# A change to a kernel

A Trainium2 kernel in raw Bass. Each change is traced through the code before it is run; then its result is given, and at the end why.

## The inputs

From the reference program:

~~~python
kernel_name = 'mk_prb_d1_jaxref_r8_8e6943'
~~~

The reference program's inputs, by name, type and shape:

~~~text
L0_attn_x: float32 [2, 1024, 128]
L0_attn_wq: float32 [1024, 128]
L0_attn_w_kv_down: float32 [64, 128]
L0_attn_w_k_up: float32 [1024, 64]
L0_attn_w_v_up: float32 [1024, 64]
L0_attn_wo: float32 [128, 1024]
L0_ffn_gate_weight: float32 [16, 128]
L0_ffn_expert_up: float32 [16, 128, 64]
L0_ffn_expert_down: float32 [16, 64, 128]
L0_ffn_shared_up: float32 [128, 256]
L0_ffn_shared_down: float32 [256, 128]
~~~

## The kernel

This version passes the check below.

~~~python
from contextlib import ExitStack
import numpy as np
import concourse.bass as bass
from concourse import mybir
f32 = mybir.dt.float32
f32r = mybir.dt.float32r
bf16 = mybir.dt.bfloat16
ALU = mybir.AluOpType
ACT = mybir.ActivationFunctionType
AX = mybir.AxisListType
P = 128
B, S, D = 2, 1024, 128
HEADS, HD, LAT = 16, 64, 64
TILES = B * S // P
QB = S // P
QUADS = HEADS // 4
UNITS = B * QUADS
HALF = HD // 2
E, EI, SI = 16, 64, 256
CH = (E * EI + SI) // P
ECH = E * EI // P
GROUPS, TOPG, TOPK = 4, 2, 4
SCALING = 2.5
EPS = 1e-5
TB = 512
LONG, SHORT = [7, 6, 5, 4], [0, 1, 2, 3]
RING = 8
LAG = 4
SLOTS = LAG + 1
PAIRS = 2
GRPS = 4 * PAIRS * UNITS
FAST = 5
SLOW = 4
def unit_of(k):
    return k // 8
def pair_of(k):
    return k % 8 // 4
def blocks_of(k, r):
    return (LONG if r < 2 else SHORT)[k % 4] + 1
def ring_col(k, r):
    return k % RING * 4 + r
QW = S // 4
PIECES = 8
EARLY = [6, 5]
LATER = sum(EARLY)
def early_pieces(w, k):
    return [sum(EARLY[:w]) + k] if k < EARLY[w] else []
def pieces_at(k):
    return [k + LATER] if 0 <= k < PIECES * UNITS - LATER else []
def quarter(e):
    return slice(e % 4 * QW, e % 4 * QW + QW)
def rope_bank(e):
    return 6 + e % 2 if e < LATER else 7
PAD = E // 2
BLOCKS = B * S // TB
PASSES, PASS_CH, DOWN_LAG = B * S // (2 * TB), 2 * ECH, 2
STACK = 16 * 4
SWAPS = 16 * 16
def block_kernel(nc, x, wq, w_down, w_kup, w_vup, wo, gate, e_up, e_down, s_up, s_down,
                 c_rope, c_ident, c_mask, c_sel, c_lower, out):
    ctx = ExitStack()
    with ctx:
        def sb(name, shape, dt, into=ctx):
            return into.enter_context(nc.sbuf_tensor(name, shape, dt))
        def sem(name):
            return ctx.enter_context(nc.semaphore(name))
        acc = sb("acc", [P, TILES, P], f32)
        rope = sb("rope", [P, 2, S], f32)
        xT = sb("xT", [P, B * S], f32)
        lT = sb("lT", [P, B * S], f32r)
        wqT = sb("wqT", [P, 2 * QUADS, P], f32)
        wkT = sb("wkT", [P, 2 * QUADS, 2, P], f32r)
        lat = sb("lat", [P, TILES, LAT], f32)
        mix = sb("mix", [P, HEADS // 2, P], f32)
        ident = sb("ident", [P, P], f32)
        identb = sb("identb", [P, P], bf16)
        mask = sb("mask", [P, S], bf16)
        prod = sb("prod", [P, 2, 2, 2, QW], f32)
        negmax = sb("negmax", [P, 4 * RING], f32)
        den = sb("den", [P, 4 * RING], f32)
        rden = sb("rden", [P, 4 * RING], f32)
        roped0 = sb("roped0", [P, 2, 2, S], f32)
        qk = [sb(f"qk{p}", [P, 2, S], f32) for p in range(PAIRS)]
        first = ExitStack()
        with first:
            xn = sb("xn", [P, TILES, P], f32, first)
            wq_raw = sb("wq_raw", [P, 2 * QUADS, D], f32, first)
            wo_raw = sb("wo_raw", [P, HEADS // 2, P], f32, first)
        roped = [roped0, sb("roped1", [P, 2, 2, S], f32)]
        early = ExitStack()
        with early:
            hid_shared = sb("hid_shared", [P, 2, CH - ECH, TB], f32, early)
            shared_out = sb("shared_out", [P, TILES, P], f32, early)
            top8 = sb("top8", [P, TILES, 8], f32, early)
            prefix = sb("prefix", [P, 2, TILES, PAD + E], f32, early)
            wk_raw = sb("wk_raw", [P, 2 * QUADS, 2, LAT], f32, early)
            wv_raw = sb("wv_raw", [P, HEADS // 2, LAT], f32, early)
            woT = sb("woT", [P, HEADS // 2, P], f32, early)
            comb3 = sb("comb3", [P, TILES, P], bf16, early)
            sel_raw = sb("sel_raw", [P, ECH * P], f32, early)
            lower = sb("lower", [P, E, E], f32, early)
            mask_raw = sb("mask_raw", [P, P], f32, early)
            gate_raw = sb("gate_raw", [E, D], f32, early)
            tokenT = sb("tokenT", [P, LAT + E], f32, early)
            wd_raw = sb("wd_raw", [P, D], f32, early)
            wdT = sb("wdT", [P, P], f32, early)
            stats = sb("stats", [P, TILES, 6], f32, early)
            mv = sb("mv", [P, TILES, 2], f32, early)
            std = sb("std", [P, 4, TILES], f32, early)
            route = sb("route", [P, 8, TILES * E], f32, early)
            hid = sb("hid", [P, ECH, TB], f32, early)
            up = sb("up", [P, CH * P], f32, early)
            down = sb("down", [P, CH, P], f32, early)
            sel = sb("sel", [P, ECH, P], bf16, early)
            cT = sb("cT", [P, B * S], bf16, early)
        prob_l = [[sb(f"prob_l{s}{a}", [P, S], f32) for a in range(2)] for s in range(2)]
        prob_s = [[sb(f"prob_s{s}{a}", [P, TB], f32) for a in range(2)] for s in range(2)]
        zig = [sb(f"zig{s}", [P, 4, 2, 2, FAST, 32], f32) for s in range(2)]
        fastT = [sb(f"fastT{s}", [P, 4, 2, 2, FAST, 32], f32) for s in range(2)]
        slowT = [sb(f"slowT{s}", [P, 2, SLOW, P], f32) for s in range(SLOTS)]
        oT = [sb(f"oT{s}", [P, 2 * P], f32) for s in range(2)]
        scaled = [sb(f"scaled{s}", [P, 2, 2, P], f32) for s in range(2)]
        ps = ctx.enter_context(nc.psum_tensor("ps", [P, 8, TB], f32))
        def long_ps(a):
            return ps[:, 2 * a:2 * a + 2, :].rearrange("p a n -> p (a n)")
        def row_ps(k, r):
            width = blocks_of(k, r) * P
            return long_ps(r)[:, 0:width] if r < 2 else ps[:, r - 2, 0:width]
        def row_sb(k, r):
            return (prob_l if r < 2 else prob_s)[k % 2][r % 2][:, 0:blocks_of(k, r) * P]
        def slow_blocks(k):
            return [(0, kb) for kb in range(FAST, blocks_of(k, 0))] + [(2, kb) for kb in range(blocks_of(k, 2))]
        def halves(bank, t):
            return ps[:, bank, :].rearrange("p (g h t j) -> p t g h j", g=2, h=4, t=2)[:, t]
        def quad_rows(weights, t):
            return weights.rearrange("p (g t) (h j) -> p t g h j", t=2, h=4)[:, t]
        in_ident, in_consts, in_small, in_wq, in_wk, in_wv, in_rope, in_exp = map(
            sem, "in_ident in_consts in_small in_wq in_wk in_wv in_rope in_exp".split())
        in_x = [sem("in_x0"), sem("in_x1")]
        zeroed, ln_var, ln_std, ln_done, dve_own = map(sem, "zeroed ln_var ln_std ln_done dve_own".split())
        wk_twice, consts_cast, first_pe, first_act, first_dve = map(
            sem, "wk_twice consts_cast first_pe first_act first_dve".split())
        comb_done, combT_pe, combT_done = map(sem, "comb_done combT_pe combT_done".split())
        up_pe, silu_act, gated, down_pe, added, shared_up, shared_act, shared_down, shared_out_done = map(
            sem, "up_pe silu_act gated down_pe added shared_up shared_act shared_down shared_out_done".split())
        long_done, short_done, max_done, exp_done, rden_done = map(
            sem, "long_done short_done max_done exp_done rden_done".split())
        slow_pe, slow_act, zig_done, pv_done, o_done, proj_pe, scaled_done, ad_done = map(
            sem, "slow_pe slow_act zig_done pv_done o_done proj_pe scaled_done ad_done".split())
        rope_pe, rope_dve, rot_done, stored = map(sem, "rope_pe rope_dve rot_done stored".split())
        in_fast = [sem("in_fast0"), sem("in_fast1")]
        in_qk = [sem("in_qk0"), sem("in_qk1")]
        block = ctx.enter_context(nc.Block())
        @block.sync
        def _(sp):
            x_tiles = x.rearrange("b (i p) d -> p (b i) d", p=P)
            for half in range(2):
                tiles = slice(QB * half, QB * half + QB)
                sp.dma_start(acc[:, tiles, :], x_tiles[:, tiles, :]).then_inc(in_x[half], 16)
            sp.dma_start(wk_raw[:, :, 0, :], w_kup.rearrange("(c p) l -> p c l", p=P)).then_inc(in_wk, 16)
            sp.dma_start(lower[:], c_lower).then_inc(in_consts, 16)
            sp.dma_start(mask_raw[:], c_mask).then_inc(in_consts, 16)
            sp.dma_start(sel_raw[:], c_sel).then_inc(in_consts, 16)
            sp.dma_start(down[:, 0:ECH, :], e_down.rearrange("(c f) i h -> (f i) c h", f=2)).then_inc(in_exp, 16)
            sp.dma_start(down[:, ECH:, :], s_down.rearrange("(c p) h -> p c h", p=P)).then_inc(in_exp, 16)
            sp.dma_start(up[:, E * EI:], s_up).then_inc(in_exp, 16)
            sp.dma_start(up[:, 0:E * EI].rearrange("p (e i) -> p e i", i=EI),
                         e_up.rearrange("e h i -> h e i")).then_inc(in_exp, 16)
            sp.dma_start(rope[:], c_rope).then_inc(in_rope, 16)
            def stack(n, p):
                for a in range(2):
                    for t in range(2):
                        head, at = 2 * p + a, HD * a + HALF * t
                        sp.dma_start(qk[p][at:at + HALF, :, :],
                                     roped[n % 2][HALF * head:HALF * head + HALF, :, t, :]).then_inc(in_qk[p], 16)
            def exchange(j):
                s = j % 2
                sp.wait_ge(zig_done, 4 * j + 4)
                if j >= 2:
                    sp.wait_ge(pv_done, 2 * (j - 1))
                for turn_ in range(4):
                    for qi in range(4):
                        ki = (qi + turn_) % 4
                        sp.dma_start(fastT[s][32 * ki:32 * ki + 32, qi],
                                     zig[s][32 * qi:32 * qi + 32, ki]).then_inc(in_fast[s], 16)
            sp.wait_ge(rot_done, PIECES)
            for p in range(PAIRS):
                stack(0, p)
            out_tiles = out.rearrange("b (i p) d -> p (b i) d", p=P)
            for k in range(-1, GRPS):
                n = unit_of(k + 3)
                if (k + 3) % 8 == 0 and 1 <= n < UNITS:
                    sp.wait_ge(rot_done, PIECES * (n + 1))
                    stack(n, 0)
                n = unit_of(k + 1)
                if (k + 1) % 8 == 0 and 1 <= n < UNITS:
                    sp.wait_ge(short_done, 2 * 8 * n)
                    stack(n, 1)
                if k >= 0 and k % 2:
                    exchange(k // 2)
                if k == GRPS // 2 + LAG + 3:
                    sp.wait_ge(ad_done, GRPS)
                    sp.dma_start(out_tiles[:, 0:QB, :], acc[:, 0:QB, :]).then_inc(stored, 16)
            sp.wait_ge(ad_done, 2 * GRPS)
            sp.dma_start(out_tiles[:, QB:, :], acc[:, QB:, :]).then_inc(stored, 16)
            sp.wait_ge(stored, 32)
        @block.tensor
        def _(pe):
            def done(ins):
                ins.then_inc(first_pe, 1)
            pe.wait_ge(in_ident, 16)
            pe.wait_ge(in_small, 16 * 3)
            nc.tensor.transpose(ps[:, 0, 0:P], wd_raw[:], ident[:])
            done(nc.tensor.transpose(ps[:, 0, P:P + E], gate_raw[:], ident[0:E, 0:E]))
            pe.wait_ge(in_wq, 16)
            for half in range(2):
                for c in range(4):
                    last = nc.tensor.transpose(ps[:, 1 + half, c * P:(c + 1) * P], wq_raw[:, 4 * half + c, :], ident[:])
                done(last)
            pe.wait_ge(wk_twice, 1)
            for half in range(2):
                for c in range(4):
                    last = nc.tensor.transpose(ps[:, 3 + half, c * P:(c + 1) * P],
                                               wk_raw[:, 4 * half + c, :, :].rearrange("p a l -> p (a l)"), ident[:])
                done(last)
            for b, bank in enumerate((7, 0, 1, 2)):
                pe.wait_ge(ln_done, 4 * (b + 1))
                if b:
                    pe.wait_ge(first_act, b)
                for c in range(4):
                    last = nc.tensor.transpose(ps[:, bank, c * P:(c + 1) * P], xn[:, 4 * b + c, :], ident[:])
                done(last)
            pe.wait_ge(first_act, 9)
            pe.wait_ge(first_dve, 2)
            for i in range(TILES):
                last = nc.tensor.matmul(ps[:, 3 + i // 4, i % 4 * (LAT + E):(i % 4 + 1) * (LAT + E)],
                                        xT[:, i * P:(i + 1) * P], tokenT[:], start=True, stop=True)
            done(last)
            for c, bank in enumerate((7, 0, 1, 2)):
                done(nc.tensor.matmul(ps[:, bank, :], wdT[:], xT[:, c * TB:(c + 1) * TB], start=True, stop=True))
            pe.wait_ge(first_act, 11)
            pe.wait_ge(in_wv, 16 * 2)
            for half in range(2):
                for c in range(4):
                    last = nc.tensor.transpose(ps[:, 5 + half, c * P:(c + 1) * P], wo_raw[:, 4 * half + c, :], ident[:])
                done(last)
            for half in range(2):
                pe.wait_ge(first_act, 16 + half)
                for c in range(4):
                    for a in range(2):
                        rows = slice(HD * a, HD * a + HD)
                        last = nc.tensor.matmul(ps[rows, 3 + half, c * P:(c + 1) * P], wv_raw[rows, 4 * half + c, :],
                                                woT[rows, 4 * half + c, :], start=True, stop=True)
                done(last)
            def rotary(e):
                n, z = e // PIECES, e % PIECES
                tokens = bass.ds(n // QUADS * S + z % 4 * QW, QW)
                for t in range(2):
                    to = ps[:, rope_bank(e), t * QW:(t + 1) * QW]
                    w = 2 * (n % QUADS) + t
                    if z < 4:
                        last = nc.tensor.matmul(to, wqT[:, w, :], xT[:, tokens], start=True, stop=True)
                    else:
                        nc.tensor.matmul(to, wkT[:, w, 0, :], lT[:, tokens], start=True, stop=False)
                        last = nc.tensor.matmul(to, wkT[:, w, 1, :], lT[:, tokens], start=False, stop=True)
                last.then_inc(rope_pe, 1)
            pe.wait_ge(in_exp, 64)
            for b in range(BLOCKS + 1):
                for c in range(CH - ECH):
                    if b == BLOCKS:
                        break
                    if b == 0:
                        pe.wait_ge(first_act, 17)
                    else:
                        pe.wait_ge(shared_act, 2 * b + c - 1)
                    nc.tensor.matmul(ps[:, 5 + c, :], up[:, (ECH + c) * P:(ECH + c + 1) * P],
                                     xT[:, b * TB:(b + 1) * TB], start=True, stop=True).then_inc(shared_up, 1)
                if b == 0:
                    continue
                pe.wait_ge(shared_act, 2 * b)
                if b == BLOCKS:
                    pe.wait_ge(consts_cast, 3)
                    pe.wait_ge(comb_done, 1)
                    for i in range(TILES):
                        bank = ps[:, 5 + i // 8, :].bitcast(bf16)
                        last = nc.tensor.transpose(bank[:, i % 8 * P:(i % 8 + 1) * P], comb3[:, i, :], identb[:])
                    last.then_inc(combT_pe, 1)
                if b <= 2:
                    pe.wait_ge(first_act, 17 + b)
                else:
                    pe.wait_ge(shared_out_done, b - 2)
                for i in range(TB // P):
                    for c in range(CH - ECH):
                        last = nc.tensor.matmul(ps[:, 3 + (b - 1) % 2, i * P:(i + 1) * P],
                                                hid_shared[:, (b - 1) % 2, c, i * P:(i + 1) * P],
                                                down[:, ECH + c, :], start=(c == 0), stop=(c == CH - ECH - 1))
                last.then_inc(shared_down, 1)
            pe.wait_ge(first_dve, 6)
            pe.wait_ge(combT_done, 1)
            pe.wait_ge(shared_out_done, BLOCKS)
            def scores(k, r, chunk):
                p, width = pair_of(k), blocks_of(k, r) * P
                rows = slice(width - P, width)
                lo, hi = chunk * TB, min(chunk * TB + TB, width)
                ended = hi == width
                for a in range(2):
                    half = slice(HD * a, HD * a + HD)
                    to = long_ps(a)[:, lo:hi] if r == 0 else ps[:, a, lo:hi]
                    mm = nc.tensor.matmul(to, qk[p][half, 0, rows], qk[p][half, 1, lo:hi], start=True, stop=True)
                    if ended:
                        mm.then_inc(long_done if r == 0 else short_done, 1)
            def long_scores(k):
                if k:
                    pe.wait_ge(max_done, 4 * k)
                if k % 4 == 0:
                    pe.wait_ge(in_qk[pair_of(k)], STACK * (unit_of(k) + 1))
                for chunk in range(2):
                    scores(k, 0, chunk)
            def short_scores(k):
                pe.wait_ge(max_done, 4 * k + 2)
                scores(k, 2, 0)
            def turn_slow(k):
                pe.wait_ge(exp_done, 4 * k + 4)
                if k:
                    pe.wait_ge(slow_act, 2 * k)
                else:
                    pe.wait_ge(added, 2 * BLOCKS)
                for a in range(2):
                    for n, (r, kb) in enumerate(slow_blocks(k)):
                        last = nc.tensor.transpose(ps[:, 4 + a, n * P:(n + 1) * P],
                                                   row_sb(k, r + a)[:, kb * P:(kb + 1) * P], ident[:])
                    last.then_inc(slow_pe, 1)
            def products(k):
                s, first = k // 2 % 2, QB * (unit_of(k) // QUADS)
                pe.wait_ge(slow_act, 2 * k + 2)
                pe.wait_ge(in_fast[s], SWAPS * (k // 4 + 1))
                if k:
                    pe.wait_ge(scaled_done, 4 * k)
                turned = [(0, kb, None) for kb in range(FAST)] + [(r, kb, n) for n, (r, kb) in enumerate(slow_blocks(k))]
                for at, (r, kb, n) in enumerate(turned):
                    for a in range(2):
                        to = ps[HD * a:HD * a + HD, 6, (r // 2) * P:(r // 2 + 1) * P]
                        probs = fastT[s][:, :, k % 2, a, kb, :] if n is None else slowT[k % SLOTS][:, a, n, :]
                        last = nc.tensor.matmul(to, lat[:, first + kb, :], probs, start=(at == 0),
                                                stop=(at == len(turned) - 1))
                last.then_inc(pv_done, 1)
            def project(k):
                m0 = unit_of(k) % QUADS * 2 + pair_of(k)
                pe.wait_ge(o_done, k + 1)
                pe.wait_ge(rope_dve, min(k + LAG + 1 + LATER, PIECES * UNITS))
                for c in range(2):
                    for a in range(2):
                        half = slice(HD * a, HD * a + HD)
                        last = nc.tensor.matmul(ps[:, 7 - a, c * P:(c + 1) * P],
                                                oT[k % 2][half, c * P:(c + 1) * P], mix[half, m0, :],
                                                start=True, stop=True)
                        if c == 1:
                            last.then_inc(proj_pe, 1)
            for w in range(PASSES):
                for k in range(PASS_CH + DOWN_LAG):
                    if k < PASS_CH:
                        c = k % ECH
                        cols = bass.ds(w * (2 * TB) + k // ECH * TB, TB)
                        if k >= 2:
                            pe.wait_ge(gated, w * PASS_CH + k - 1)
                        elif w:
                            pe.wait_ge(gated, w * PASS_CH)
                        nc.tensor.matmul(ps[:, k % 2, :], up[:, c * P:(c + 1) * P], xT[:, cols],
                                         start=True, stop=True)
                        nc.tensor.matmul(ps[:, 2 + k % 2, :], sel[:, c, :], cT[:, cols],
                                         start=True, stop=True).then_inc(up_pe, 1)
                    if w == PASSES - 1 and k == PASS_CH:
                        pe.wait_ge(gated, PASSES * PASS_CH)
                        long_scores(0)
                    for e in early_pieces(w, k):
                        if e >= 2:
                            pe.wait_ge(rope_dve, e - 1)
                        rotary(e)
                    d = k - DOWN_LAG
                    if d >= 0:
                        c = d % ECH
                        pe.wait_ge(gated, w * PASS_CH + d + 1)
                        if d == 0:
                            pe.wait_ge(added, w * 2 + BLOCKS)
                        for i in range(TB // P):
                            last = nc.tensor.matmul(ps[:, 4 + d // ECH, i * P:(i + 1) * P],
                                                    hid[:, c, i * P:(i + 1) * P], down[:, c, :],
                                                    start=(c == 0 and i == 0), stop=(c == ECH - 1 and i == TB // P - 1))
                        last.then_inc(down_pe, 1)
            for k in range(-1, GRPS + LAG + 1):
                if 0 <= k and k + 1 < GRPS:
                    long_scores(k + 1)
                if k >= LAG + 1:
                    project(k - LAG - 1)
                if 0 <= k < GRPS:
                    turn_slow(k)
                for e in pieces_at(k):
                    if k >= LAG + 1:
                        pe.wait_ge(scaled_done, 4 * (k - LAG - 1) + 2)
                    pe.wait_ge(rope_dve, e)
                    rotary(e)
                if k + 1 < GRPS:
                    short_scores(k + 1)
                if LAG <= k < GRPS + LAG:
                    products(k - LAG)
        @block.scalar
        def _(act):
            def copy(dst, src, scale=1.0):
                return nc.scalar.activation(dst, src, ACT.Copy, scale=scale)
            def copied(ins):
                ins.then_inc(first_act, 1)
            def bank4(bank):
                return ps[:, bank, :].rearrange("p (c n) -> p c n", c=4)
            act.dma_start(ident[:], c_ident).then_inc(in_ident, 16)
            for half in range(2):
                act.dma_start(wd_raw[LAT * half:LAT * half + LAT, :], w_down).then_inc(in_small, 16)
            act.dma_start(gate_raw[:], gate).then_inc(in_small, 16)
            act.dma_start(wq_raw[:], wq.rearrange("(c p) d -> p c d", p=P)).then_inc(in_wq, 16)
            act.dma_start(wo_raw[:].rearrange("p c r -> p (c r)"), wo).then_inc(in_wv, 16)
            act.dma_start(wv_raw[:], w_vup.rearrange("(c p) l -> p c l", p=P)).then_inc(in_wv, 16)
            act.wait_ge(ln_var, 1)
            nc.scalar.activation(std[:, 1, :], std[:, 0, :], ACT.Sqrt).then_inc(ln_std, 1)
            act.wait_ge(first_pe, 1)
            copy(wdT[:], ps[:, 0, 0:P])
            copy(tokenT[:, 0:LAT], ps[:, 0, 0:LAT])
            copied(copy(tokenT[:, LAT:], ps[:, 0, P:P + E]))
            for half in range(2):
                act.wait_ge(first_pe, 2 + half)
                for t in range(2):
                    last = copy(quad_rows(wqT[:, 4 * half:4 * half + 4, :], t), halves(1 + half, t), HD ** -0.5)
                copied(last)
            for half in range(2):
                act.wait_ge(first_pe, 4 + half)
                for t in range(2):
                    last = copy(quad_rows(wkT[:, 4 * half:4 * half + 4, 0, :], t), halves(3 + half, t))
                copied(last)
            for b, bank in enumerate((7, 0, 1, 2)):
                act.wait_ge(first_pe, 6 + b)
                copied(copy(xT[:, b * TB:(b + 1) * TB], ps[:, bank, :]))
            by_token = ps[:, 3:7, 0:4 * (LAT + E)].rearrange("p b (i n) -> p b i n", i=4)
            act.wait_ge(first_pe, 10)
            copied(nc.scalar.activation(route[:, 0, :].rearrange("p (b i e) -> p b i e", b=4, i=4),
                                        by_token[:, :, :, LAT:], ACT.Exp, scale=-1.0))
            copied(copy(lat[:].rearrange("p (b i) l -> p b i l", i=4), by_token[:, :, :, 0:LAT]))
            for c, bank in enumerate((7, 0, 1, 2)):
                act.wait_ge(first_pe, 11 + c)
                copied(copy(lT[:, c * TB:(c + 1) * TB], ps[:, bank, :]))
            for half in range(2):
                act.wait_ge(first_pe, 15 + half)
                copied(copy(woT[:, 4 * half:4 * half + 4, :], bank4(5 + half)))
            for half in range(2):
                act.wait_ge(first_pe, 17 + half)
                copied(copy(mix[:, 4 * half:4 * half + 4, :], bank4(3 + half)))
            for b in range(BLOCKS + 1):
                for c in range(CH - ECH):
                    if b == BLOCKS:
                        break
                    act.wait_ge(shared_up, 2 * b + c + 1)
                    if b >= 2:
                        act.wait_ge(shared_down, b - 1)
                    nc.scalar.activation(hid_shared[:, b % 2, c, :], ps[:, 5 + c, :], ACT.Silu).then_inc(shared_act, 1)
                if b == BLOCKS:
                    act.wait_ge(combT_pe, 1)
                    for half in range(2):
                        last = copy(cT[:, half * S:(half + 1) * S], ps[:, 5 + half, :].bitcast(bf16))
                    last.then_inc(combT_done, 1)
                if b:
                    act.wait_ge(shared_down, b)
                    copy(shared_out[:, 4 * b - 4:4 * b, :], bank4(3 + (b - 1) % 2)).then_inc(shared_out_done, 1)
            for w in range(PASSES):
                for k in range(PASS_CH):
                    act.wait_ge(up_pe, w * PASS_CH + k + 1)
                    if w * PASS_CH + k >= ECH:
                        act.wait_ge(down_pe, w * PASS_CH + k - ECH + 1)
                    nc.scalar.activation(hid[:, k % ECH, :], ps[:, k % 2, :], ACT.Silu).then_inc(silu_act, 1)
            def copy_output(k):
                act.wait_ge(pv_done, k + 1)
                if k >= 2:
                    act.wait_ge(proj_pe, 2 * (k - 1))
                copy(oT[k % 2][:], ps[:, 6, 0:2 * P]).then_inc(o_done, 1)
            def scale_rows(k):
                act.wait_ge(rden_done, k + 1)
                if k >= 2:
                    act.wait_ge(ad_done, 2 * (k - 1))
                for a in range(2):
                    act.wait_ge(proj_pe, 2 * k + a + 1)
                    for c in range(2):
                        col = ring_col(k, 2 * c + a)
                        copy(scaled[k % 2][:, a, 1 - c, :], ps[:, 7 - a, c * P:(c + 1) * P],
                             rden[:, col:col + 1]).then_inc(scaled_done, 1)
            def softmax_exp(k, r):
                col = ring_col(k, r)
                act.wait_ge(max_done, 4 * k + r + 1)
                row = row_sb(k, r)
                nc.scalar.activation(row, row, ACT.Exp, bias=negmax[:, col:col + 1], scale=-1.0,
                                     accum_out=den[:, col:col + 1]).then_inc(exp_done, 1)
            def copy_slow(k, a):
                act.wait_ge(slow_pe, 2 * k + a + 1)
                if k >= SLOTS:
                    act.wait_ge(pv_done, k - SLOTS + 1)
                copy(slowT[k % SLOTS][:, a], ps[:, 4 + a, :].rearrange("p (c n) -> p c n", c=SLOW)).then_inc(slow_act, 1)
            for k in range(-1, GRPS + LAG + 1):
                if k >= LAG + 1:
                    scale_rows(k - LAG - 1)
                if k + 1 < GRPS:
                    softmax_exp(k + 1, 0)
                    softmax_exp(k + 1, 1)
                if 0 <= k < GRPS:
                    copy_slow(k, 0)
                    copy_slow(k, 1)
                if k + 1 < GRPS:
                    softmax_exp(k + 1, 2)
                    softmax_exp(k + 1, 3)
                if LAG <= k < GRPS + LAG:
                    copy_output(k - LAG)
        @block.vector
        def _(dve):
            own = [0]
            def then(ins):
                own[0] += 1
                ins.then_inc(dve_own, 1)
                dve.wait_ge(dve_own, own[0])
            for i in range(TILES):
                if i % QB == 0:
                    dve.wait_ge(in_x[i // QB], 16)
                last = nc.vector.bn_stats(stats[:, i, :], acc[:, i, :])
            then(last)
            for i in range(TILES):
                last = nc.vector.bn_aggr(mv[:, i, :], stats[:, i, :])
            then(last)
            nc.vector.tensor_scalar(std[:, 0, :], mv[:, :, 1], EPS, None, ALU.add).then_inc(ln_var, 1)
            dve.wait_ge(ln_std, 1)
            then(nc.vector.reciprocal(std[:, 2, :], std[:, 1, :]))
            then(nc.vector.tensor_tensor(std[:, 3, :], std[:, 0, :], std[:, 2, :], ALU.mult))
            then(nc.vector.tensor_tensor(std[:, 2, :], std[:, 1, :], std[:, 3, :], ALU.add))
            then(nc.vector.tensor_scalar(std[:, 3, :], std[:, 2, :], 0.5, None, ALU.mult))
            then(nc.vector.reciprocal(std[:, 0, :], std[:, 3, :]))
            for i in range(TILES):
                nc.vector.tensor_scalar(xn[:, i, :], acc[:, i, :], mv[:, i, 0:1], std[:, 0, i:i + 1],
                                        ALU.subtract, ALU.mult).then_inc(ln_done, 1)
            for half in range(2):
                dve.wait_ge(first_act, 4 + half)
                for t in range(2):
                    hi = quad_rows(wkT[:, 4 * half:4 * half + 4, 0, :].bitcast(f32), t)
                    last = nc.vector.tensor_tensor(quad_rows(wkT[:, 4 * half:4 * half + 4, 1, :], t),
                                                   halves(3 + half, t), hi, ALU.subtract)
                last.then_inc(first_dve, 1)
            def turn(e):
                if e >= 2:
                    dve.wait_ge(rot_done, e - 1)
                dve.wait_ge(rope_pe, e + 1)
                halves_ = ps[:, rope_bank(e), :].rearrange("p (t n) -> p t n", t=2)
                nc.vector.tensor_tensor(prod[:, e % 2], halves_.unsqueeze(2).broadcast_to([P, 2, 2, QW]),
                                        rope[:, :, quarter(e)].unsqueeze(1).broadcast_to([P, 2, 2, QW]),
                                        ALU.mult).then_inc(rope_dve, 1)
            dve.wait_ge(first_act, 10)
            G = TILES * GROUPS
            r_ = [route[:, n, :] for n in range(8)]
            then(nc.vector.tensor_scalar(r_[1], r_[0], 1.0, None, ALU.add))
            then(nc.vector.reciprocal(r_[2], r_[1]))
            four = r_[2].rearrange("p (g a b) -> p g a b", a=2, b=2)
            big, small = r_[3][:, 0:2 * G], r_[3][:, 2 * G:4 * G]
            nc.vector.tensor_tensor(big.rearrange("p (g a) -> p g a", a=2), four[:, :, :, 0], four[:, :, :, 1], ALU.max)
            then(nc.vector.tensor_tensor(small.rearrange("p (g a) -> p g a", a=2), four[:, :, :, 0], four[:, :, :, 1],
                                         ALU.min))
            b2, s2 = big.rearrange("p (g a) -> p g a", a=2), small.rearrange("p (g a) -> p g a", a=2)
            first, a1, a2, second = (r_[4][:, n * G:(n + 1) * G] for n in range(4))
            nc.vector.tensor_tensor(first, b2[:, :, 0], b2[:, :, 1], ALU.max)
            nc.vector.tensor_tensor(a1, b2[:, :, 0], b2[:, :, 1], ALU.min)
            then(nc.vector.tensor_tensor(a2, s2[:, :, 0], s2[:, :, 1], ALU.max))
            then(nc.vector.tensor_tensor(second, a1, a2, ALU.max))
            gsum, grank, gmask = (r_[5][:, n * G:(n + 1) * G] for n in range(3))
            then(nc.vector.tensor_tensor(gsum, first, second, ALU.add))
            def ranks(vals, n, over, ties, low_n, result):
                v = vals.rearrange("p (t e) -> p t e", e=n)
                other = v.unsqueeze(2).broadcast_to([P, TILES, n, n])
                this = v.unsqueeze(3).broadcast_to([P, TILES, n, n])
                nc.vector.tensor_tensor(over, other, this, ALU.is_gt)
                then(nc.vector.tensor_tensor(ties, other, this, ALU.is_equal))
                then(nc.vector.tensor_tensor(ties, ties, low_n.unsqueeze(1).broadcast_to([P, TILES, n, n]), ALU.mult))
                then(nc.vector.tensor_tensor(over, over, ties, ALU.add))
                then(nc.vector.tensor_reduce(result.rearrange("p (t e) -> p t e", e=n), over, AX.X, ALU.add))
            lower4 = lower[:, 0:GROUPS, 0:GROUPS]
            cmp4 = [r_[n].rearrange("p (t a b) -> p t a b", a=GROUPS, b=GROUPS) for n in (6, 7)]
            dve.wait_ge(in_consts, 16 * 3)
            ranks(gsum, GROUPS, cmp4[0], cmp4[1], lower4, grank)
            then(nc.vector.tensor_scalar(gmask, grank, float(TOPG), None, ALU.is_lt))
            masked = r_[1]
            then(nc.vector.tensor_tensor(masked.rearrange("p (g e) -> p g e", e=E // GROUPS),
                                         r_[2].rearrange("p (g e) -> p g e", e=E // GROUPS),
                                         gmask.unsqueeze(2).broadcast_to([P, G, E // GROUPS]), ALU.mult))
            by_tile = [r_[n].rearrange("p (t e) -> p t e", e=E) for n in range(8)]
            for i in range(TILES):
                last = nc.vector.max(top8[:, i, :], by_tile[1][:, i, :])
            then(last)
            fourth = top8[:, :, TOPK - 1:TOPK].broadcast_to([P, TILES, E])
            dve.wait_ge(zeroed, 1)
            nc.vector.tensor_tensor(by_tile[3], by_tile[1], fourth, ALU.is_gt)
            then(nc.vector.tensor_tensor(prefix[:, 0, :, PAD:], by_tile[1], fourth, ALU.is_equal))
            nc.vector.tensor_reduce(r_[7][:, 0:TILES], by_tile[3], AX.X, ALU.add)
            nc.vector.tensor_copy(by_tile[5], prefix[:, 0, :, PAD:])
            shift, at = 1, 0
            while shift < E:
                then(nc.vector.tensor_tensor(prefix[:, 1 - at, :, PAD:], prefix[:, at, :, PAD:],
                                             prefix[:, at, :, PAD - shift:PAD + E - shift], ALU.add))
                shift, at = 2 * shift, 1 - at
            then(nc.vector.tensor_tensor(by_tile[4], prefix[:, at, :, PAD:],
                                         r_[7][:, 0:TILES].unsqueeze(2).broadcast_to([P, TILES, E]), ALU.add))
            then(nc.vector.tensor_scalar(r_[6], r_[4], float(TOPK), None, ALU.is_le))
            then(nc.vector.tensor_tensor(r_[5], r_[5], r_[6], ALU.mult))
            then(nc.vector.tensor_tensor(r_[4], r_[5], r_[3], ALU.add))
            then(nc.vector.tensor_tensor(r_[5], r_[2], r_[4], ALU.mult))
            chosen = r_[5].rearrange("p (t e) -> p t e", e=E)
            then(nc.vector.tensor_reduce(r_[6][:, 0:TILES], chosen, AX.X, ALU.add))
            then(nc.vector.tensor_scalar(r_[6][:, TILES:2 * TILES], r_[6][:, 0:TILES], 1e-20, None, ALU.add))
            then(nc.vector.reciprocal(r_[6][:, 0:TILES], r_[6][:, TILES:2 * TILES]))
            then(nc.vector.tensor_tensor(r_[7].rearrange("p (t e) -> p t e", e=E), chosen,
                                         r_[6][:, 0:TILES].unsqueeze(2).broadcast_to([P, TILES, E]), ALU.mult))
            then(nc.vector.tensor_scalar(r_[0], r_[7], SCALING, None, ALU.mult))
            rest = r_[0]
            for part in range(3):
                to = comb3[:, :, 32 * part:32 * part + E]
                left = rest.rearrange("p (t e) -> p t e", e=E)
                if part == 2:
                    nc.vector.tensor_copy(to, left).then_inc(comb_done, 1)
                else:
                    then(nc.vector.tensor_copy(to, left))
                    nxt = r_[1 + part]
                    then(nc.vector.tensor_tensor(nxt.rearrange("p (t e) -> p t e", e=E), left, to, ALU.subtract))
                    rest = nxt
            def add_down(w, block_):
                dve.wait_ge(added, BLOCKS)
                dve.wait_ge(down_pe, w * PASS_CH + (block_ + 1) * ECH)
                rows = acc[:, bass.ds(w * (2 * TB // P) + block_ * (TB // P), TB // P), :]
                nc.vector.tensor_tensor(rows, rows, ps[:, 4 + block_, :].rearrange("p (c n) -> p c n", c=4),
                                        ALU.add).then_inc(added, 1)
            for c, bank in enumerate((7, 0, 1, 2)):
                dve.wait_ge(first_act, 12 + c)
                rows, cols = slice(LAT, 2 * LAT), slice(c * TB, (c + 1) * TB)
                nc.vector.tensor_tensor(lT[rows, cols], ps[rows, bank, :], lT[rows, cols].bitcast(f32),
                                        ALU.subtract).then_inc(first_dve, 1)
            dve.wait_ge(in_rope, 16)
            def row_max(k, r):
                col, width = ring_col(k, r), blocks_of(k, r) * P
                if r < 2:
                    dve.wait_ge(long_done, 2 * k + r + 1)
                else:
                    dve.wait_ge(short_done, 2 * k + r - 1)
                if k >= 2:
                    dve.wait_ge(slow_pe, 2 * (k - 1))
                nc.vector.tensor_tensor_reduce(row_sb(k, r), row_ps(k, r), mask[:, S - width:], -1.0, 3e38,
                                               ALU.add, ALU.min,
                                               accum_out=negmax[:, col:col + 1]).then_inc(max_done, 1)
            def reciprocals(k):
                cols = slice(ring_col(k, 0), ring_col(k, 0) + 4)
                dve.wait_ge(exp_done, 4 * k + 4)
                nc.vector.reciprocal(rden[:, cols], den[:, cols]).then_inc(rden_done, 1)
            def turn_fast(k, a):
                dve.wait_ge(exp_done, 4 * k + a + 1)
                if k >= 4:
                    dve.wait_ge(in_fast[k // 2 % 2], SWAPS * (k // 4))
                nc.vector.transpose(zig[k // 2 % 2][:, :, k % 2, a].rearrange("p c b n -> p b c n"),
                                    row_sb(k, a)[:, 0:FAST * P].rearrange("p (b c n) -> p b c n", b=FAST, c=4))\
                    .then_inc(zig_done, 1)
            for w in range(PASSES):
                for k in range(PASS_CH):
                    dve.wait_ge(silu_act, w * PASS_CH + k + 1)
                    nc.vector.tensor_tensor(hid[:, k % ECH, :], hid[:, k % ECH, :], ps[:, 2 + k % 2, :],
                                            ALU.mult).then_inc(gated, 1)
                    for e in early_pieces(w, k):
                        turn(e)
                    if k == ECH + DOWN_LAG:
                        add_down(w, 0)
                if w == PASSES - 1:
                    row_max(0, 0)
                    row_max(0, 1)
                add_down(w, 1)
            for k in range(-1, GRPS):
                if 0 <= k and k + 1 < GRPS:
                    row_max(k + 1, 0)
                    row_max(k + 1, 1)
                if k >= 0:
                    turn_fast(k, 0)
                    turn_fast(k, 1)
                if k + 1 < GRPS:
                    row_max(k + 1, 2)
                    row_max(k + 1, 3)
                if k >= 0:
                    reciprocals(k)
                for e in pieces_at(k):
                    turn(e)
        @block.gpsimd
        def _(pool):
            pool.wait_ge(in_wk, 16)
            nc.gpsimd.tensor_copy(wk_raw[:, :, 1, :], wk_raw[:, :, 0, :]).then_inc(wk_twice, 1)
            nc.gpsimd.memset(comb3[:], 0.0)
            nc.gpsimd.memset(prefix[:, :, :, 0:PAD], 0.0).then_inc(zeroed, 1)
            pool.wait_ge(in_ident, 16)
            nc.gpsimd.tensor_copy(identb[:], ident[:]).then_inc(consts_cast, 1)
            pool.wait_ge(in_consts, 16 * 3)
            nc.gpsimd.memset(mask[:, 0:S - P], 0.0)
            nc.gpsimd.tensor_copy(mask[:, S - P:], mask_raw[:]).then_inc(consts_cast, 1)
            nc.gpsimd.tensor_copy(sel[:].rearrange("p c n -> p (c n)"), sel_raw[:]).then_inc(consts_cast, 1)
            for b in range(BLOCKS):
                pool.wait_ge(shared_out_done, b + 1)
                rows = acc[:, 4 * b:4 * b + 4, :]
                nc.gpsimd.tensor_tensor(rows, rows, shared_out[:, 4 * b:4 * b + 4, :], ALU.add).then_inc(added, 1)
            def rotate(e):
                n, z = e // PIECES, e % PIECES
                pool.wait_ge(rope_dve, e + 1)
                if n >= 2 and z == 0:
                    for p in range(PAIRS):
                        pool.wait_ge(in_qk[p], STACK * (n - 1))
                x1, x2 = prod[:, e % 2, 0], prod[:, e % 2, 1]
                to = roped[n % 2][:, z // 4, :, quarter(e)]
                nc.gpsimd.tensor_tensor(to[:, 0, :], x1[:, 0, :], x2[:, 1, :], ALU.subtract)
                nc.gpsimd.tensor_tensor(to[:, 1, :], x2[:, 0, :], x1[:, 1, :], ALU.add).then_inc(rot_done, 1)
            def add_head(k, a):
                lower_i, gap = SHORT[k % 4], LONG[k % 4] - SHORT[k % 4]
                rows = acc[:, bass.ds(unit_of(k) // QUADS * QB + lower_i, 2, step=gap), :]
                if 2 * k + a:
                    pool.wait_ge(ad_done, 2 * k + a)
                pool.wait_ge(scaled_done, 4 * k + 2 * a + 2)
                nc.gpsimd.tensor_tensor(rows, rows, scaled[k % 2][:, a], ALU.add).then_inc(ad_done, 1)
            for e in range(LATER):
                rotate(e)
            pool.wait_ge(added, 2 * BLOCKS)
            for k in range(-1, GRPS + LAG + 1):
                if k >= LAG + 1:
                    add_head(k - LAG - 1, 0)
                    add_head(k - LAG - 1, 1)
                for e in pieces_at(k):
                    rotate(e)
def kernel(L0_attn_x, L0_attn_wq, L0_attn_w_kv_down, L0_attn_w_k_up, L0_attn_w_v_up, L0_attn_wo,
           L0_ffn_gate_weight, L0_ffn_expert_up, L0_ffn_expert_down, L0_ffn_shared_up, L0_ffn_shared_down):
    import concourse.bacc as bacc
    from concourse.bass_utils import run_bass_kernel_spmd
    inv_freq = (np.float32(1.0) / np.float32(10000.0) ** (np.arange(0, HD, 2, dtype=np.float32) / np.float32(HD)))
    angle = (np.arange(S, dtype=np.float32)[None, :] * inv_freq[:, None]).astype(np.float32)
    rope = np.stack([np.cos(angle), np.sin(angle)], 1).astype(np.float32)
    rope = np.ascontiguousarray(np.tile(rope, (4, 1, 1)))
    sel = np.zeros((P, ECH, P), np.float32)
    for part in range(3):
        for e in range(E):
            sel[32 * part + e, e // 2, EI * (e % 2):EI * (e % 2) + EI] = 1.0
    lower = np.ascontiguousarray(np.broadcast_to(np.tril(np.ones((E, E), np.float32), -1), (P, E, E)))
    arrays = {
        "x": L0_attn_x, "wq": L0_attn_wq, "w_down": L0_attn_w_kv_down, "w_kup": L0_attn_w_k_up,
        "w_vup": L0_attn_w_v_up, "wo": L0_attn_wo, "gate": L0_ffn_gate_weight, "e_up": L0_ffn_expert_up,
        "e_down": L0_ffn_expert_down, "s_up": L0_ffn_shared_up, "s_down": L0_ffn_shared_down,
        "c_rope": rope, "c_ident": np.eye(P, dtype=np.float32),
        "c_mask": np.triu(np.full((P, P), -1e30, np.float32), 1),
        "c_sel": sel.reshape(P, ECH * P), "c_lower": lower,
    }
    nc = bacc.Bacc("TRN2", target_bir_lowering=False, num_devices=1)
    args = []
    for name in list(arrays):
        a = np.ascontiguousarray(arrays[name])
        arrays[name] = a
        args.append(nc.dram_tensor(name, a.shape, mybir.dt.from_np(a.dtype), kind="ExternalInput").ap())
    args.append(nc.dram_tensor("out", (B, S, D), f32, kind="ExternalOutput").ap())
    block_kernel(nc, *args)
    r = run_bass_kernel_spmd(nc, [arrays], core_ids=[0])
    return r.results[0]["out"]
~~~

## The check

Each version is built for the chip and then run in the instruction-level simulator with its race detector on. The run must end, and the outputs must be finite and agree with the reference within bounds. A version can fail by a data race, a semaphore race, a deadlock, NaN or inf, wrong values, a read of memory that it has not written, or a refusal by the build. The simulator fills memory that was never written with NaN and refuses most reads of bytes that still belong to an earlier tile.

## Change 1, to the kernel above

~~~diff
--- before.py
+++ after.py
@@ -188,14 +188,6 @@
                 stack(0, p)
             out_tiles = out.rearrange("b (i p) d -> p (b i) d", p=P)
             for k in range(-1, GRPS):
-                n = unit_of(k + 3)
-                if (k + 3) % 8 == 0 and 1 <= n < UNITS:
-                    sp.wait_ge(rot_done, PIECES * (n + 1))
-                    stack(n, 0)
-                n = unit_of(k + 1)
-                if (k + 1) % 8 == 0 and 1 <= n < UNITS:
-                    sp.wait_ge(short_done, 2 * 8 * n)
-                    stack(n, 1)
                 if k >= 0 and k % 2:
                     exchange(k // 2)
                 if k == GRPS // 2 + LAG + 3:
@@ -203,6 +195,8 @@
                     sp.dma_start(out_tiles[:, 0:QB, :], acc[:, 0:QB, :]).then_inc(stored, 16)
             sp.wait_ge(ad_done, 2 * GRPS)
             sp.dma_start(out_tiles[:, QB:, :], acc[:, QB:, :]).then_inc(stored, 16)
+            for p in range(PAIRS):
+                sp.wait_ge(in_qk[p], STACK * UNITS)
             sp.wait_ge(stored, 32)
         @block.tensor
         def _(pe):
@@ -473,6 +467,12 @@
                     if w * PASS_CH + k >= ECH:
                         act.wait_ge(down_pe, w * PASS_CH + k - ECH + 1)
                     nc.scalar.activation(hid[:, k % ECH, :], ps[:, k % 2, :], ACT.Silu).then_inc(silu_act, 1)
+            def stack(n, p):
+                for a in range(2):
+                    for t in range(2):
+                        head, at = 2 * p + a, HD * a + HALF * t
+                        act.dma_start(qk[p][at:at + HALF, :, :],
+                                      roped[n % 2][HALF * head:HALF * head + HALF, :, t, :]).then_inc(in_qk[p], 16)
             def copy_output(k):
                 act.wait_ge(pv_done, k + 1)
                 if k >= 2:
@@ -500,6 +500,14 @@
                     act.wait_ge(pv_done, k - SLOTS + 1)
                 copy(slowT[k % SLOTS][:, a], ps[:, 4 + a, :].rearrange("p (c n) -> p c n", c=SLOW)).then_inc(slow_act, 1)
             for k in range(-1, GRPS + LAG + 1):
+                n = unit_of(k + 2)
+                if (k + 2) % 8 == 0 and 1 <= n < UNITS:
+                    act.wait_ge(rot_done, PIECES * (n + 1))
+                    stack(n, 0)
+                n = unit_of(k)
+                if k > 0 and k % 8 == 0:
+                    act.wait_ge(short_done, 2 * 8 * n)
+                    stack(n, 1)
                 if k >= LAG + 1:
                     scale_rows(k - LAG - 1)
                 if k + 1 < GRPS:
@@ -508,11 +516,11 @@
                 if 0 <= k < GRPS:
                     copy_slow(k, 0)
                     copy_slow(k, 1)
+                if LAG <= k < GRPS + LAG:
+                    copy_output(k - LAG)
                 if k + 1 < GRPS:
                     softmax_exp(k + 1, 2)
                     softmax_exp(k + 1, 3)
-                if LAG <= k < GRPS + LAG:
-                    copy_output(k - LAG)
         @block.vector
         def _(dve):
             own = [0]
~~~

### Trace

1. The hunks, in order.
- SP loop: both later `stack` calls go, with their waits on `rot_done` and `short_done`. SP keeps `stack(0, p)`, `exchange` and the output stores.
- SP tail: new waits `in_qk[p] >= STACK * UNITS`.
- ACT: a local `stack(n, p)` using `act.dma_start`, reading `roped`, writing `qk[p]`, incrementing `in_qk[p]`.
- ACT loop head: `stack(n, 0)` at `(k + 2) % 8 == 0` and `stack(n, 1)` at `k > 0 and k % 8 == 0`.
- ACT loop: `copy_output(k - LAG)` moves ahead of `softmax_exp(k + 1, 2)` and `(k + 1, 3)`. This touches bank 6, `oT`, `o_done`, `exp_done`.

2. Constants: UNITS = 2*4 = 8, GRPS = 4*2*8 = 64, LAG = 4, LATER = 11, STACK = 64 (four DMAs of 16). The ACT loop runs k from -1 to 68.

3. Legality of the moved DMAs. They are plain f32 to f32, 32 partitions, with no cast or transpose. The Trainium skill says plain DMAs from the ACT queue are HWDGE, like SP's. Shapes and slices equal SP's. `act`, `qk`, `roped` and `in_qk` are all in scope, so this closes.

4. Does the wait for `stack(n, 0)` deadlock ACT? At k = 8n-2 it waits `rot_done >= 8(n+1)`. The last piece is e = 8n+7, met at k = 8n-4 on PE, DVE and Pool.
- First trip, n = 1, k = 6: it needs 16 rotations, the last with e = 15 at k = 4. PE's iteration 4 needs exps of group 4 (ACT iteration 3) and `copy_slow(3)` (ACT iteration 3). DVE's `turn(15)` follows `row_max(5, 3)`, which needs `short_scores(5)`, in PE's iteration 4 after the rotary. None needs ACT iteration 6.
- Middle trip, n = 4, k = 30: e = 39 at k = 28. PE waits `scaled_done >= 4*23+2`, from `scale_rows(23)` in ACT iteration 28. `project(23)` needs `copy_output(23)`, ACT iteration 27. Both are behind ACT already.
- Last, n = 7, k = 54: it waits 64, and e = 63 comes at k = 52. No cycle.

5. Is `qk[0]` free then? Its last unit n-1 reads are group 8n-5, issued by PE in iteration 8n-6, before the rotary of e = 8n+7. Matmuls complete in program order per the Trainium skill, and `rope_pe`, `rope_dve`, `rot_done` chain from that rotary. PE next needs `qk[0]` at `long_scores(8n)`, in PE iteration 8n-1, under `pe.wait_ge(in_qk[pair_of(k)], STACK * (unit_of(k) + 1))`. ACT issues the DMAs at 8n-2 and first needs the new scores in `softmax_exp(8n, 0)` at 8n-1, so no circle.

6. `stack(n, 1)` at k = 8n waits `short_done >= 16n`, that is groups 0 to 8n-1, finished by PE iteration 8n-2. Those are the last reads of `qk[1]` for unit n-1. `roped[n % 2]` was already waited for by ACT at 8n-2. The consumer is `long_scores(8n+4)`, PE iteration 8n+3. It is issued in time, and ACT does not need it until iteration 8n+3.

7. Pool reuse of `roped`: `rotate(8n)` waits `in_qk[p] >= STACK * (n - 1)` at k = 8n-11. The stacks of unit n-2 are issued by ACT at 8n-18 and 8n-16, earlier. For n = 2 only SP's `stack(0, p)` is needed. No deadlock and no early overwrite.

8. Can increments from two queues on `in_qk` be mixed up? Stack n must be issued only after stack n-1 landed. For p = 0 the `rot_done` chain passes through a PE rotary after `long_scores(8(n-1))`, which waited `64n`. For p = 1 `short_done >= 16n` lies after `long_scores(8n-4)`, which waited `64n`. So every threshold is met by exactly its own DMAs, including SP's first stack followed by ACT's second.

9. The guard on `stack(n, 1)` lost `n < UNITS`. At k = 64 the test `k > 0 and k % 8 == 0` holds, with n = 8. ACT waits `short_done >= 128`; the total is 2*64 = 128, so it is met. Then `stack(8, 1)` copies `roped[0]` into `qk[1]` and takes `in_qk[1]` to 576.
- Writes against reads: all score matmuls are complete at 128, so no reader of `qk[1]` remains. The earlier write by `stack(7, 1)` landed, since PE waited 512 before group 60.
- Its source: `roped[0]` was last written for unit 6, ordered by `rot_done >= 64` at k = 54. No rotation follows, and every byte is initialised.
- Values: nobody reads `qk[1]` later, so the output is unaffected.

10. Does this extra copy disturb the SP tail wait? `in_qk[1] >= 512` is true before the extra DMAs are issued; extra increments only push it higher. `in_qk[0]` ends at exactly 512. The tail does not wait for the last 64 increments, so that DMA is not formally awaited at the end. No later access to its bytes and no clear of the semaphore appears in the kernel. The Trainium skill does not say that an unawaited final DMA is an error. This is the residual risk.

11. Moving `copy_output`. In ACT iteration k it waits `pv_done >= k-3`, from `products(k-4)` at the end of PE iteration k. PE first does `short_scores(k+1)`, which waits `max_done >= 4(k+1)+2`: rows 0 and 1 only, given by DVE before `row_max(k+1, 2)`. `turn_slow(k)` needs exps of group k, from ACT iteration k-1, and `slow_act 2k`, also k-1. `products(k-4)` needs `scaled_done 4(k-4)`, from `scale_rows(k-5)` at the head of ACT iteration k, and `in_fast` for j = (k-4)//2, whose zig groups are at most k-3. Nothing needs `softmax_exp(k+1, 2)`. No deadlock; at k = 4 `scaled_done` is not even waited for.

12. Does anything lean on the old order? `project` waits `o_done` explicitly, and `turn_slow` and `reciprocals` wait `exp_done` explicitly. Bank 6 is rewritten by `project` only after `o_done`, and by the next `products` only after `scaled_done`. `oT[k % 2]` is guarded by `proj_pe >= 2(k-1)`. `rden` ring reuse: `reciprocals(k)` waits `exp_done 4k+4`, from ACT iteration k-1, while group k-8 was scaled at k-3. At the tail, k = 64 to 67, only `copy_output` runs, as before.

13. SP without the stacks: `exchange(j)` keeps its waits, and the wait `ad_done >= 64` at k = 39 needs work of iteration 36 only, with exchanges up to 16 already issued. `stack(0, p)` still precedes the loop. This closes.

14. Weighing: waits travel with the moved copies, and every reuse closes. The riskiest new access is the stray `stack(8, 1)` at k = 64 into `qk[1]`. `act.wait_ge(short_done, 2 * 8 * n)` orders it after the last reader, and its data is never used. The forecast is a pass, with slight doubt over that final copy.

Verdict before the run: it passes the check (chance of passing: 80 in 100).

### Result

The version failed with a semaphore race.

~~~text
SemaphoreRace: The program ends on core 0 but no engine of the core is ordered after these semaphore increments. Wait for each on core 0 before the program ends (a plain Pool drain also waits for Pool's own DMAs):
  semaphore $152 in_qk1: Activation (I-6059) (incremented it to 528), Activation (I-6060) (incremented it to 544), Activation (I-6061) (incremented it to 560), Activation (I-6062) (incremented it to 576)
~~~

## Trying a fix

Steps 9 and 10 of the trace already found this: the guard that lost `n < UNITS` lets k = 64 issue `stack(8, 1)`. Its four DMAs are the message's increments of `in_qk1` to 528, 544, 560 and 576, while the tail waits only for `STACK * UNITS` = 512. Restoring the bound removes them.

~~~diff
--- before.py
+++ after.py
@@ -506,5 +506,5 @@
                     stack(n, 0)
                 n = unit_of(k)
-                if k > 0 and k % 8 == 0:
+                if k % 8 == 0 and 1 <= n < UNITS:
                     act.wait_ge(short_done, 2 * 8 * n)
                     stack(n, 1)
~~~

With n limited to 1 through 7, the Activation queue issues seven stacks per pair after the one from SP, so both semaphores end at 8 * 64 = 512, exactly what the SP tail awaits. At k = -1 and k = 0 no stack is issued, as before. The moved copies and `copy_output` keep their waits. What remains is a second fault hidden by the end-of-program message, which seems unlikely since the orderings traced above close. Chance of passing: 93 in 100.

The patched version passed the check.

The pass confirms that the bound on n cures the fault: the useless copy and its four increments are gone, while the later stacks on the Activation queue, the tail waits and the moved `copy_output` all stay. It adds no wait and gives up nothing of the change. The other guard, at `(k + 2) % 8 == 0`, already had `n < UNITS`. The patched version was not run on a chip.

## Why change 1 failed

Some engine of the core has to be ordered after every DMA's semaphore increment by the time the program ends; the rule comes from the message. Before the change, SP's loop ended at GRPS and its guard held `n < UNITS`, so PE's last waits on `in_qk` covered every stack.

On a chip the values would be unaffected: no later instruction reads `qk[1]`. Whether DMAs and semaphore writes still in flight at program end do harm there is not settled by the printed code (not run).

The trace in hindsight. Step 10 went wrong. It saw that the tail leaves the last 64 increments unawaited, then let that stand for want of a stated rule against it.

The printed code pointed the other way. The passing kernel ends with `sp.wait_ge(stored, 32)`, which guards nothing later in the program, and the change itself adds a tail wait on `in_qk` for exactly `STACK * UNITS` as soon as the stacks leave SP. Both suggest that final DMA increments are meant to be awaited.

Step 14 then named this copy as the riskiest access but judged it only by data hazards on `qk[1]`. Steps 4 to 8 and 11, on deadlock, buffer reuse and the moved `copy_output`, hold, and the patched version, which keeps all of those lines, passes. One aside in step 12 is too narrow: at k = 64 to 67 it is not true that "only `copy_output` runs", since `scale_rows` runs there too, and in the failing version the stray stack runs at k = 64. The argument about the moved `copy_output` does not rest on it.

To carry over. When DMAs move to another engine's loop, compare the trip count under the new guard with the old one, and check that some engine is ordered after every one of their semaphore increments before the program ends. For a DMA semaphore a wait for its final value does that; for Pool's own DMAs the message also allows a plain Pool drain.
